# A change to a kernel

A Trainium2 kernel in raw Bass. Each change is traced through the code before it is run; then its result is given, and at the end why.

## The inputs

From the reference program:

~~~python
kernel_name = 'mk_flamingo_gated_d2_seqx_r8_daa9d4'
~~~

The reference program's inputs, by name, type and shape:

~~~text
x: float32 [16, 64, 256]
ctx_2048: float32 [16, 64, 256]
g_xattn: float32 [2]
g_ffn: float32 [2]
L0_xattn_ln_w: float32 [256]
L0_xattn_ln_b: float32 [256]
L0_xattn_wq: float32 [2048, 256]
L0_xattn_wq_scale: float32 []
L0_xattn_q_in_scale: float32 [256]
L0_xattn_wqx: float32 [2048, 256]
L0_xattn_wqx_scale: float32 []
L0_xattn_qx_in_scale: float32 [256]
L0_xattn_wk: float32 [1024, 256]
L0_xattn_wk_scale: float32 []
L0_xattn_k_in_scale: float32 [256]
L0_xattn_wv: float32 [1024, 256]
L0_xattn_wv_scale: float32 []
L0_xattn_v_in_scale: float32 [256]
L0_xattn_w_kv_x: float32 [2048, 256]
L0_xattn_qln_w: float32 [128]
L0_xattn_qln_b: float32 [128]
L0_xattn_kln_w: float32 [128]
L0_xattn_kln_b: float32 [128]
L0_xattn_qxln_w: float32 [128]
L0_xattn_qxln_b: float32 [128]
L0_xattn_kxln_w: float32 [128]
L0_xattn_kxln_b: float32 [128]
L0_xattn_wproj: float32 [256, 4096]
L0_xattn_proj_w_scale: float32 []
L0_xattn_proj_in_scale: float32 []
L0_xattn_proj_smooth: float32 [4096]
L0_ffn_router_w: float32 [32, 256]
L0_ffn_w_gate: float32 [32, 256, 96]
L0_ffn_w_up: float32 [32, 256, 96]
L0_ffn_w_down: float32 [32, 96, 256]
L1_xattn_gamma: float32 []
L1_ffn_gate_W_packed: int32 [2048, 128]
L1_ffn_gate_scales: float32 [2048, 8]
L1_ffn_up_W_packed: int32 [2048, 128]
L1_ffn_up_scales: float32 [2048, 8]
L1_ffn_down_W_packed: int32 [256, 1024]
L1_ffn_down_scales: float32 [256, 64]
~~~

## The kernel

This version passes the check below. Parts that the changes do not touch are left out, as marked.

~~~python
from contextlib import ExitStack
import numpy as np
import concourse.bass as bass
from concourse import mybir
ALU = mybir.AluOpType
ACT = mybir.ActivationFunctionType
AX = mybir.AxisListType
F32 = mybir.dt.float32
F32R = mybir.dt.float32r
BF16 = mybir.dt.bfloat16
U16 = mybir.dt.uint16
FP8 = mybir.dt.float8e4
I32 = mybir.dt.int32
P = 128
BATCH, SEQ, HID = 16, 64, 256
TOKENS = BATCH * SEQ
TILES = TOKENS // P
CH = HID // P
HEADS, GROUPS, HD = 16, 8, 128
HPG = HEADS // GROUPS
EPS = 1e-5
FP8_MAX = 448.0
V_LNW, V_LNB, V_IN, V_HLN, V_SMOOTH, V_SCALAR = 0, 2, 4, 12, 20, 52
S_WQ, S_WQX, S_WK, S_WV, S_PW, S_PI, S_GX0, S_GX1, S_GF0, S_GF1, S_GAMMA = range(V_SCALAR, V_SCALAR + 11)
N_VEC = V_SCALAR + 11
EXPERTS, EXPERT_ROWS = 32, 96
STEPS = 8
# ... lines 28 to 33 stand in the diff
            if ready is not None:
                dve.wait_ge(*ready(n))
            nc.vector.bn_stats(stats[:, n, :], x[:, n, :]).then_inc(stats_out, 1)
        for n in range(4 * f, 4 * f + 4):
            dve.wait_ge(stats_out, s0 + 4 * f + n + 1)
            nc.vector.bn_aggr(mv[:, n, :], stats[:, n, :]).then_inc(stats_out, 1)
def row_rstd(nc, pool, mv, rstd, half_neg, stats_in, s0, chain, c0, halves=(0, 1), twice=False):
    for f in halves:
        cols = slice(4 * f, 4 * f + 4)
# ... lines 43 to 46 left out
        nc.gpsimd.tensor_tensor(rstd[:, cols], rstd[:, cols], half_neg[:, cols], ALU.pow).then_inc(chain, 1)
def row_scale(nc, dve, x, h, mv, rstd, rstd_in, d0, done, halves=(0, 1)):
    for n in range(4 * halves[0], 4 * halves[-1] + 4):
        if n % 4 == 0:
            dve.wait_ge(rstd_in, d0 + 2 * (n // 4) + 2)
        nc.vector.tensor_scalar(h[:, n, :], x[:, n, :], mv[:, n, 0:1], rstd[:, n:n + 1],
                                ALU.subtract, ALU.mult).then_inc(done, 1)
# ... lines 54 to 59 left out
def gated_attention(nc, k, a):
    x, ident, vec, ps = k.x, k.ident, k.vec, k.ps
    with ExitStack() as st:
        sb = lambda name, shape, dt: st.enter_context(nc.sbuf_tensor(name, shape, dt))
        sem = lambda name: st.enter_context(nc.semaphore(name))
# ... lines 65 to 79 left out
        CENTRED = 6
# ... lines 81 to 94 left out
        mx = sb("mx", [P, 2, 8], F32)
        total = sb("total", [P, 2, 8], F32)
        probs = sb("probs", [P, 2, 8, SEQ], F32)
# ... lines 98 to 111 left out
        PROJ, S_BANK, PT_BANK, CAT_BANK = 0, 4, 5, 6
# ... lines 113 to 138 left out
        def _(pe):
# ... lines 140 to 193 left out
            def values(u, r):
                pe.wait_ge(s["pt_copied"], 2 * u + r + 1)
                if r == 0:
                    pe.wait_ge(s["v_copied"], 4 * u + 4)
                    if u > 0:
                        pe.wait_ge(s["out_added"], 2 * u)
                else:
                    pe.wait_ge(s["cat_taken0"], 2 * u + 2)
                col = (1 - r) * HD
                for pair in range(4):
                    for b in range(2):
                        rows = slice(64 * b, 64 * b + 64)
                        last = mm(ps[:, CAT_BANK + b, pair * P:pair * P + P], v_rows[rows, u % 3, pair, col:col + HD],
                                  pT[rows, pair, :], start=True, stop=True)
                        if pair == 3:
                            last.then_inc(s["pv_ready"], 1)
# ... lines 210 to 250 left out
            for q in range(4):
                pe.wait_ge(s["row_normed"], 2 * q + 2)
                for c in range(CH):
                    for t in range(2):
                        last = nc.tensor.transpose(ps[:, ROW_BANKS[q], c * 256 + t * P:c * 256 + t * P + P],
                                                   h_rows[:, 2 * q + t, c * P:c * P + P], ident[:])
                last.then_inc(s["rows_turned"], 1)
# ... lines 258 to 263 stand in the diff
                act.wait_ge(s["wt_centred"], CH * g + c + 1)
                for cols, kind in W_BLOCKS:
                    scale = 1.0 if kind is None else w_scale[:, CH * kind + c:CH * kind + c + 1]
                    last = nc.scalar.activation(wt_hi[:, g % 2, c, cols], w_in[:, c, cols], ACT.Copy, scale=scale)
# ... lines 268 to 274 left out
            def squares(h, i):
                n = 4 * h + i
                act.wait_ge(s["proj_ready"], n + 1)
                if n >= 2:
                    act.wait_ge(s["rstd_step"], n - 1)
                    act.wait_ge(s["sq_done"], n - 1)
                for j in range(6):
                    bank = PROJ + 2 * (i % 2) + j // 4
                    last = nc.scalar.activation(square[:, i % 2, j, :], ps[:, bank, (j % 4) * P:(j % 4) * P + P], ACT.Square,
                                                scale=float(HD) ** -0.5, accum_out=sumsq[:, i % 2, j:j + 1])
                last.then_inc(s["sq_done"], 1)
            def copy_values(h, i):
                if h >= 3:
                    act.wait_ge(s["pv_ready"], 4 * (h - 3) + 4)
                nc.scalar.copy(v_rows[:, h % 3, i, :], ps[:, PROJ + 2 * (i % 2) + 1, 256:512]).then_inc(s["v_copied"], 1)
            def keys(h, i):
                t = 4 * (h % 2) + i
                act.wait_ge(s["tk_ready"], 4 * h + i + 1)
                if i % 2:
                    for r in range(2):
                        nc.scalar.activation(qT[:, r, 2 * t:2 * t + 2].rearrange("p b h s -> p h b s"),
                                             ps[:, PROJ + 2, 256 * r:256 * r + 256].rearrange("p (h b s) -> p h b s", h=HPG, b=2),
                                             ACT.Identity, bias=vec[:, V_HLN + 2 * r + 1:V_HLN + 2 * r + 2],
                                             scale=vec[:, V_HLN + 2 * r:V_HLN + 2 * r + 1])
# ... lines 299 to 314 left out
            def exponent(u, r):
                act.wait_ge(s["shifted"], 2 * u + r + 1)
                nc.scalar.activation(probs[:, r], probs[:, r], ACT.Exp, scale=float(HD) ** -0.5).then_inc(s["exp_done"], 1)
# ... lines 318 to 592 left out
class TurnedNorm:
    def __init__(self, nc, k, st, name, interleaved):
        sb = lambda n, shape, dt: st.enter_context(nc.sbuf_tensor(name + n, shape, dt))
        sem = lambda n: st.enter_context(nc.semaphore(name + n))
        self.nc, self.k, self.interleaved = nc, k, interleaved
# ... lines 598 to 601 left out
        self.stats_done, self.rstd_step, self.normed, self.turned, self.high, self.low = [
            sem(n) for n in ("stats_done", "rstd_step", "row_normed", "rows_turned", "h_high", "h_low")]
    def vector_stats(self, dve, halves=(0, 1)):
        row_stats(self.nc, dve, self.k.x, self.stats, self.mv, self.stats_done, 0, halves=halves)
# ... lines 606 to 609 left out
    def vector_low(self, dve):
        nc, k = self.nc, self.k
        for j in range(2 * CH):
            half, c = divmod(j, CH)
            cols = slice(half * 512, half * 512 + 512)
            dve.wait_ge(self.high, j + 1)
            nc.vector.tensor_tensor(k.hT_lo[:, c, cols], k.ps[:, j, :], k.hT_hi[:, c, cols].bitcast(F32), ALU.subtract
                                    ).then_inc(self.low, 1)
    def tensor(self, pe):
# ... lines 619 to 624 stand in the diff
                src = rows.rearrange("p (j c) -> p c j", c=CH)[:, c, :] if self.interleaved else rows[:, c * P:c * P + P]
                last = nc.tensor.transpose(k.ps[:, j, t * P:t * P + P], src, k.ident[:])
            last.then_inc(self.turned, 1)
    def scalar(self, act):
        nc, k = self.nc, self.k
        for j in range(2 * CH):
            half, c = divmod(j, CH)
            act.wait_ge(self.turned, j + 1)
            nc.scalar.copy(k.hT_hi[:, c, half * 512:half * 512 + 512], k.ps[:, j, :]).then_inc(self.high, 1)
C_HEADS, C_DIM, C_PARTS = 8, 8, 4
C_ROWS = C_DIM * C_PARTS
C_GROUP = P // C_ROWS
class Context:
    def __init__(self, nc, k, a, st):
# ... lines 639 to 670 stand in the diff
        nc.gpsimd.memset(self.mx[:], 0.0)
# ... lines 672 to 679 stand in the diff
        self.nc, self.k, self.a = nc, k, a
        E = EXPERTS
        self.r_rows = sb("r_rows", [P, CH, E], F32)
# ... lines 683 to 685 left out
        self.probs = sb("probs", [P, TILES, E], F32)
        self.rest = sb("rest", [P, TILES, E], F32)
        self.parts = sb("parts", [P, TILES, 3, E], BF16)
        self.col = sb("col", [P, TILES], F32)
        self.top = sb("top", [P, TILES, 8], F32)
        (self.r_in, self.split, self.logits_ready, self.shifted, self.exp_done, self.chain_step, self.parts_ready, self.rw_turned,
         self.rw_copied) = [st.enter_context(nc.semaphore("route_" + n)) for n in (
             "r_in", "split", "logits_ready", "shifted", "exp_done", "chain_step", "parts_ready", "rw_turned", "rw_copied")]
    def sync(self, sp):
        sp.dma_start(self.r_rows[:], self.a["router"]).then_inc(self.r_in, 16)
    def tensor_logits(self, pe):
        nc, k, E = self.nc, self.k, EXPERTS
        pe.wait_ge(self.split, 2)
# ... lines 699 to 711 left out
    def scalar_exponent(self, act):
        act.wait_ge(self.shifted, 1)
        self.nc.scalar.activation(self.probs[:], self.probs[:], ACT.Exp).then_inc(self.exp_done, 1)
# ... lines 715 to 725 left out
        nc, probs, rest, top, col, parts, step = self.nc, self.probs, self.rest, self.top, self.col, self.parts, self.chain_step
# ... lines 727 to 758 left out
class FourBitWeights:
    WALL = 6 * 2 * P
    def __init__(self, nc, k, a, st):
        sb = lambda n, shape, dt: st.enter_context(nc.sbuf_tensor("ffn_" + n, shape, dt))
# ... lines 763 to 768 left out
        self.spread = sb("spread", [P, 3, HID], U16)
        self.mag = sb("mag", [P, 3, HID], U16)
        self.sign = sb("sign", [P, 3, HID], U16)
        self.values = sb("values", [P, 3, HID], U16)
        self.s = {n: st.enter_context(nc.semaphore("ffn_" + n))
                  for n in ("w_in0", "w_in1", "unpack", "w_ready", "w_hi_done", "w_lo_done")}
        self.turn = TurnedNorm(nc, k, st, "ffn_", interleaved=True)
    def arrived(self, eng, j, b):
        eng.wait_ge(self.s[f"w_in{b}"], 32 * (j + 1))
    def load(self, sp, j, b):
        sp.dma_start(self.codes[:, b], self.a["codes"][2 * j + b]).then_inc(self.s[f"w_in{b}"], 16)
        sp.dma_start(self.w_scales[:, b], self.a["code_scales"][2 * j + b]).then_inc(self.s[f"w_in{b}"], 16)
    def unpack(self, dve, j, b, part, free):
# ... lines 782 to 786 left out
        if part == 0:
# ... lines 788 to 792 left out
            nc.vector.tensor_scalar(self.mag[:], self.spread[:], 2, 0x1C1C, ALU.logical_shift_left, ALU.bitwise_and).then_inc(s["unpack"], 1)
# ... lines 794 to 797 left out
        for nibble in range(2):
            last = nc.vector.scalar_tensor_tensor(
                self.w_all[:, b, :].rearrange("p (a c n) -> p a c n", a=3, c=2)[:, :, nibble, :],
                self.values[:].bitcast(FP8).rearrange("p a (n c) -> p a c n", c=2)[:, :, nibble, :], 64.0,
# ... lines 802 to 808 stand in the diff
        self.unpack(dve, 0, 0, 1, False)
        self.turn.vector_rows(dve, halves=(0,))
    def scalar_ahead(self, act):
        act.wait_ge(self.s["w_ready"], 1)
        self.nc.scalar.copy(self.w_hi[:, 0, :], self.w_all[:, 0, :]).then_inc(self.s["w_hi_done"], 1)
    def gpsimd_ahead(self, pool):
        self.turn.gpsimd(pool, halves=(0,))
        pool.wait_ge(self.s["w_hi_done"], 1)
        for piece in range(0, self.WALL, LOW_PIECE):
            cols = slice(piece, piece + LOW_PIECE)
# ... lines 819 to 821 left out
def gated_mlp(nc, k, a, name, moe, gain):
    NBLK = 3 if moe else 2
    STEPS = 8
    WG, WD = NBLK * P, NBLK * HID
    WALL = 2 * CH * WG + WD
    ps, x, ident = k.ps, k.x, k.ident
    func = ACT.Silu if moe else ACT.Gelu_apprx_tanh
    G_BANK, U_BANK, R_BANK, OUT = 0, 1, 2, 4
    with ExitStack() as st:
        sb = lambda n, shape, dt: st.enter_context(nc.sbuf_tensor(name + n, shape, dt))
        sem = lambda n: st.enter_context(nc.semaphore(name + n))
# ... lines 833 to 845 left out
        turn = TurnedNorm(nc, k, st, name, interleaved=False) if moe else k.ffn.turn
# ... lines 847 to 853 left out
        def _(sp):
# ... lines 855 to 872 left out
            if not moe:
                out_rows = k.out.rearrange("b s d -> (b s) d").rearrange("(n p) d -> p n d", p=P)
                for q in range(TILES // 2):
                    sp.wait_ge(s["x_updated"], q + 1)
                    sp.dma_start(out_rows[:, 2 * q:2 * q + 2, :], x[:, 2 * q:2 * q + 2, :]).then_inc(s["stored"], 16)
                sp.wait_ge(s["stored"], 16 * (TILES // 2))
        @block.gpsimd
        def _(pool):
            nc.gpsimd.memset(zero[:], 0.0).then_inc(s["zeroed"], 1)
            def low(j, b, free):
                pool.wait_ge(s["w_hi_done"], 2 * j + b + 1)
                for piece in range(0, WALL, LOW_PIECE):
                    cols = slice(piece, piece + LOW_PIECE)
# ... lines 886 to 895 left out
            with pool.Fori(1, STEPS // 2) as j:
                low(j, 0, True)
                low(j, 1, True)
# ... lines 899 to 904 stand in the diff
                mm(ps[:, OUT + o, :], zero[:, 0:P], zero[:], start=True, stop=False, skip_group_check=True)
            def half_block(j, b, blk, half, first=False):
                v = 2 * NBLK * (2 * j + b) + 2 * blk + half
# ... lines 908 to 910 left out
                for sem_free, sem_ready, bank, base in (("act_done", "g_ready", G_BANK, 0), (used, "u_ready", U_BANK, CH * WG)):
# ... lines 912 to 914 left out
                    for n, (c, w, h) in enumerate(steps):
                        col = base + c * WG + blk * P
                        last = mm(ps[:, bank, :], w[:, b, col:col + P], h[:, c, tokens], start=(n == 0), stop=(n == len(steps) - 1))
                    last.then_inc(s[sem_ready], 1)
                if moe:
# ... lines 920 to 925 stand in the diff
                        pe.wait_ge(s["inner_done"], v)
                    mm(ps[:, R_BANK, :], pick[:, b, blk * P:blk * P + P], k.rwT[:, tokens], start=True, stop=True
                       ).then_inc(s["r_ready"], 1)
            def down(j, b, blk, half):
                v = 2 * NBLK * (2 * j + b) + 2 * blk + half
                pe.wait_ge(s["in_lo_done"], v + 1)
                for o in range(CH):
                    for w, h in ((w_hi, in_hi), (w_lo, in_hi), (w_hi, in_lo)):
                        col = 2 * CH * WG + blk * HID + o * P
# ... lines 935 to 947 left out
            pe.wait_ge(turn.low, 2 * CH)
# ... lines 949 to 954 left out
            for j in range(2 * CH):
                half, o = divmod(j, CH)
                pe.wait_ge(s["out_copied"], j + 1)
                for t in range(4 * half, 4 * half + 4):
                    bank = t // 2
# ... lines 960 to 1020 left out
        def _(dve):
# ... lines 1022 to 1063 left out
            for q in range(TILES // 2):
                dve.wait_ge(s["turned"], q + 1)
                rows = x[:, 2 * q:2 * q + 2, :].rearrange("p t o -> p (t o)")
# ... lines 1067 to 1070 left out
    k.context = Context(nc, k, a, k.context_stack)
    with ExitStack() as st:
        sb = lambda n, shape, dt: st.enter_context(nc.sbuf_tensor("moe_" + n, shape, dt))
# ... lines 1074 to 1079 left out
        sb = lambda n, shape, dt: st.enter_context(nc.sbuf_tensor("ffn_" + n, shape, dt))
# ... lines 1081 to 1083 left out
    k.late_stack.close()
    k.context_stack.close()
def channel_attention(nc, k, a):
    x, ident, vec, ps = k.x, k.ident, k.vec, k.ps
# ... lines 1088 to 1117 stand in the diff
        @block.sync
        def _(sp):
            k.ffn.load(sp, 0, 0)
            k.ffn.load(sp, 0, 1)
# ... lines 1122 to 1358 stand in the diff
    with ExitStack() as ctx:
        sb = lambda name, shape, dt: ctx.enter_context(nc.sbuf_tensor(name, shape, dt))
        k.x = sb("x_rows", [P, TILES, HID], F32)
        k.ident = sb("ident", [P, P], F32)
        k.vec = sb("vec", [P, N_VEC], F32)
        k.gain = sb("gain", [P, 4], F32)
        k.eps = sb("eps", [P, 8], F32)
        k.half_neg = sb("half_neg", [P, 8], F32)
        k.ps = ctx.enter_context(nc.psum_tensor("ps", [P, 8, 512], F32))
        for stage in stages:
            stage(nc, k, a)
def pack_vectors(v):
    col = lambda n: np.ascontiguousarray(np.asarray(v[n]).reshape(-1, P).T)
    row = lambda n, i=0: np.broadcast_to(np.asarray(v[n]).reshape(-1)[i], (P, 1))
# ... lines 1373 to 1380 left out
    return np.ascontiguousarray(np.concatenate(parts, axis=1))
def lay_out(inputs):
    v = {n: np.asarray(x) for n, x in inputs.items()}
    arrays = {"x": v["x"], "ctx": v["ctx_2048"], "vec": pack_vectors(v)}
    arrays["ident"] = np.eye(P, dtype=np.float32)
    by_group = lambda n, heads: v["L0_xattn_" + n].reshape(-1, GROUPS, heads * HD, CH, P).transpose(0, 1, 4, 3, 2)
    blocks = [by_group("wq", HPG)[0], by_group("wqx", HPG)[0], by_group("wk", 1)[0], *by_group("w_kv_x", 1), by_group("wv", 1)[0]]
    arrays["wt"] = np.concatenate(blocks, axis=3)
    arrays["wp"] = v["L0_xattn_wproj"].reshape(HID, 2, GROUPS, HPG, HD).transpose(2, 4, 1, 3, 0).reshape(GROUPS, HD, 2 * HPG, HID)
# ... lines 1390 to 1402 stand in the diff
    arrays["minus"] = minus
    arrays["router"] = v["L0_ffn_router_w"].T.reshape(CH, P, EXPERTS).transpose(1, 0, 2)
    wide = [v[n].reshape(STEPS, EXPERTS // STEPS, CH, P, EXPERT_ROWS).transpose(0, 3, 2, 1, 4).reshape(STEPS, P, -1)
# ... lines 1406 to 1408 left out
    rows = np.arange(EXPERTS * EXPERT_ROWS) // EXPERT_ROWS
# ... lines 1410 to 1419 left out
def kernel(**inputs):
# ... lines 1421 to 1423 left out
    arrays = lay_out(inputs)
# ... lines 1425 to 1429 left out
~~~

## The check

Each version is built for the chip and then run in the instruction-level simulator with its race detector on. The run must end, and the outputs must be finite and agree with the reference within bounds. A version can fail by a data race, a semaphore race, a deadlock, NaN or inf, wrong values, a read of memory that it has not written, or a refusal by the build. The simulator fills memory that was never written with NaN and refuses most reads of bytes that still belong to an earlier tile.

## Change 1, to the kernel above

~~~diff
--- before.py
+++ after.py
@@ -28,6 +28,10 @@
 LOW_PIECE = 384
 class Core:
     pass
+def keep_busy(nc, k, bank, count):
+    for _ in range(count):
+        nc.tensor.matmul(k.ps[:, bank, :].rearrange("p (r n) -> p r n", r=4), k.ident[:],
+                         k.ident[:].unsqueeze(1).broadcast_to([P, 4, P]), start=True, stop=True)
 def row_stats(nc, dve, x, stats, mv, stats_out, s0, ready=None, halves=(0, 1)):
     for f in halves:
         for n in range(4 * f, 4 * f + 4):
@@ -258,6 +262,7 @@
             pe.wait_ge(s["c_low"], CH)
             for h in range(UNITS + 2):
                 step(h)
+            keep_busy(nc, k, 2, 3)
         @block.scalar
         def _(act):
             def weights_high(g, c):
@@ -619,6 +624,8 @@
         nc, k = self.nc, self.k
         for j in range(2 * CH):
             half, c = divmod(j, CH)
+            if self.interleaved and j == CH:
+                keep_busy(nc, k, 7, 2)
             pe.wait_ge(self.normed, 4 * half + 4)
             for t in range(4):
                 rows = self.h[:, half * 4 + t, :]
@@ -639,32 +646,34 @@
         sb = lambda n, shape, dt: st.enter_context(nc.sbuf_tensor("context_" + n, shape, dt))
         self.nc, self.k, self.a = nc, k, a
         self.rows = sb("rows", [P, TILES, HID], F32)
-        self.hi = sb("hi", [P, TILES, HID], F32R)
-        self.lo = sb("lo", [P, TILES, HID], F32R)
-        self.spread_in = sb("spread_in", [P, 16, P], F32)
+        self.split = sb("split", [P, BATCH, HID], F32R)
+        self.turned = sb("turned", [P, CH, TOKENS], F32)
+        self.spread_in = sb("spread_in", [P, 4, P], F32)
         self.minus_in = sb("minus_in", [P, 2, P], F32)
-        self.spread = sb("spread", [P, 16, P], F32R)
+        self.spread = sb("spread", [P, 4, P], F32R)
         self.minus = sb("minus", [P, 2, P], F32R)
         self.mx = sb("mx", [P, CH, P], F32)
-        self.vmask = sb("vmask", [P, 2, CH, C_HEADS, 2 * C_ROWS], F32)
-        self.rows_in, self.spread_arrived, self.minus_arrived, self.high, self.zeroed = [
-            st.enter_context(nc.semaphore("context_" + n)) for n in ("rows_in", "spread_arrived", "minus_arrived", "high", "zeroed")]
+        self.vmask = sb("vmask", [P, 2, CH, C_HEADS, C_ROWS], F32)
+        self.rows_in, self.spread_arrived, self.minus_arrived, self.turned_in, self.high, self.zeroed = [
+            st.enter_context(nc.semaphore("context_" + n))
+            for n in ("rows_in", "spread_arrived", "minus_arrived", "turned_in", "high", "zeroed")]
     def sync(self, sp):
         a = self.a
         sp.dma_start(self.rows[:], a["ctx"].rearrange("b s d -> (b s) d").rearrange("(n p) d -> p n d", p=P)).then_inc(self.rows_in, 16)
         sp.dma_start(self.spread_in[:], a["spread"]).then_inc(self.spread_arrived, 16)
         sp.dma_start(self.minus_in[:], a["minus"]).then_inc(self.minus_arrived, 16)
+        sp.dma_start(self.turned[:], a["ctxT"]).then_inc(self.turned_in, 16)
     def scalar(self, act):
         act.wait_ge(self.rows_in, 16)
-        self.nc.scalar.copy(self.hi[:], self.rows[:]).then_inc(self.high, 1)
+        split_high(self.nc.scalar.copy, self.split, self.rows, 0, TILES, self.high)
     def scalar_constants(self, act):
         act.wait_ge(self.spread_arrived, 16)
         self.nc.scalar.copy(self.spread[:], self.spread_in[:])
         act.wait_ge(self.minus_arrived, 16)
         self.nc.scalar.copy(self.minus[:], self.minus_in[:])
     def vector(self, dve):
-        dve.wait_ge(self.high, 1)
-        self.nc.vector.tensor_tensor(self.lo[:], self.rows[:], self.hi[:].bitcast(F32), ALU.subtract)
+        dve.wait_ge(self.high, 2)
+        split_low(self.nc, self.split, self.rows, 0, TILES, None)
     def gpsimd(self, pool):
         nc = self.nc
         nc.gpsimd.memset(self.vmask[:], 0.0).then_inc(self.zeroed, 1)
@@ -672,8 +681,18 @@
         pool.wait_ge(self.zeroed, 1)
         for par in range(2):
             for head in range(C_HEADS):
-                col = C_ROWS + head % C_GROUP * C_DIM
-                nc.gpsimd.memset(self.vmask[:, par, :, head, col:col + C_DIM], 1.0)
+                col = 2 * C_DIM + head // 2 % 2
+                nc.gpsimd.memset(self.vmask[:, par, :, head, col:col + 1], 1.0)
+def split_high(copy, split, rows, first, last, done):
+    for par in range(2):
+        dst = split[0:64].rearrange("p (n b) f -> p n b f", b=2)[:, first:last, par]
+        copy(dst, rows[64 * par:64 * par + 64, first:last]).then_inc(done, 1)
+def split_low(nc, split, rows, first, last, done):
+    for par in range(2):
+        pairs = split[:].rearrange("p (n b) f -> p n b f", b=2)[:, first:last, par]
+        low = nc.vector.tensor_tensor(pairs[64:128], rows[64 * par:64 * par + 64, first:last], pairs[0:64].bitcast(F32), ALU.subtract)
+        if done is not None:
+            low.then_inc(done, 1)
 class Router:
     def __init__(self, nc, k, a, st):
         sb = lambda n, shape, dt: st.enter_context(nc.sbuf_tensor("route_" + n, shape, dt))
@@ -802,7 +821,7 @@
                 self.w_scales[:, b], ALU.mult, ALU.mult)
         last.then_inc(s["w_ready"], 1)
     def vector_stats_ahead(self, dve, x_done):
-        dve.wait_ge(x_done, 8)
+        dve.wait_ge(x_done, TILES // 2)
         self.turn.vector_stats(dve, halves=(0,))
     def vector_ahead(self, dve):
         self.unpack(dve, 0, 0, 0, False)
@@ -899,6 +918,7 @@
         @block.tensor
         def _(pe):
             mm = nc.tensor.matmul
+            keep_busy(nc, k, G_BANK, 5 if moe else 2)
             turn.tensor(pe)
             pe.wait_ge(s["zeroed"], 1)
             for o in range(2 * CH):
@@ -920,6 +940,7 @@
                     if blk == 0 and half == 0:
                         pe.wait_ge(s[f"pick_in{b}"], 16 * (j + 1))
                     if first:
+                        keep_busy(nc, k, R_BANK, 3)
                         router.tensor_turn(pe)
                         pe.wait_ge(router.rw_copied, 1)
                     else:
@@ -1088,30 +1109,43 @@
     k.late_stack = ExitStack()
     k.ffn = FourBitWeights(nc, k, a, k.late_stack)
     with ExitStack() as st:
-        sb = lambda n, shape, dt: st.enter_context(nc.sbuf_tensor("ca_" + n, shape, dt))
-        sem = lambda n: st.enter_context(nc.semaphore("ca_" + n))
-        h_hi = sb("h_hi", [P, TILES, HID], F32R)
-        h_lo = sb("h_lo", [P, TILES, HID], F32R)
-        cT = sb("cT", [P, CH, TOKENS], F32)
+        sb = lambda name, shape, dt: st.enter_context(nc.sbuf_tensor("ca_" + name, shape, dt))
+        sem = lambda name: st.enter_context(nc.semaphore("ca_" + name))
         gain = sb("gain", [P, 1], F32)
         h = sb("h", [P, TILES, HID], F32)
         stats = sb("stats", [P, TILES, 6], F32)
         mv = sb("mv", [P, TILES, 2], F32)
         rstd = sb("rstd", [P, TILES], F32)
-        c_rows, c_hi, c_lo = k.context.rows, k.context.hi, k.context.lo
+        split = sb("split", [P, BATCH, HID], F32R)
+        c_split, cT = k.context.split, k.context.turned
         spread, minus, mx, vmask = k.context.spread, k.context.minus, k.context.mx, k.context.vmask
-        qk_rows = sb("qk_rows", [P, 2, 2, 2, HID], F32R)
-        mT = sb("mT", [P, HID], F32R)
-        probs = sb("probs", [P, 4, 512], F32)
-        inv = sb("inv", [P, HID], F32)
+        qk_rows = sb("qk_rows", [P, 3, 2, 2, HID], F32R)
+        mT = sb("mT", [P, 2, HID], F32R)
+        probs = sb("probs", [P, C_HEADS, 512], F32)
+        turned = sb("turned", [P, HID], F32)
+        inv = sb("inv", [P, HID // 32, 2], F32)
+        weighed = sb("weighed", [P, HID], F32)
         part = sb("part", [P, HID], F32)
-        s = {n: sem(n) for n in ("stats_done", "rstd_step", "row_normed", "c_turned", "c_copied", "h_high", "rest_high", "h_low", "gain_ready",
-                                 "rep_ready", "rep_copied", "a_ready", "a_reduced", "mt_ready", "mt_copied", "b_ready",
-                                 "exp_done", "pv_done", "values_set", "inverted", "weighed", "out_taken")}
-        A_BANK, B_BANK, REP_BANK, MT_BANK = 0, 2, 5, 6
-        OUT_BANK = (4, 7)
+        s = {n: sem(n) for n in ("stats_done", "rstd_step", "row_normed", "h_high", "rest_high", "h_low", "rest_low", "gain_ready",
+                                 "a_ready", "a_taken", "b_ready", "b_taken", "pv_done", "values_set",
+                                 "out_taken", "inverted", "scaled", "turned_back", "weighed")}
+        A_BANK, B_BANK, OUT_BANK = 0, 4, 7
+        PAIRS = C_HEADS // 2
+        FIRST_TILES = 2
         block = st.enter_context(nc.Block())
-        LAST = BATCH // 2 - 1
+        def a_use(b, what):
+            return (PAIRS + 1) * b + what
+        TURN = PAIRS
+        b_use = {}
+        for b, group in ((0, 0), (0, 1), (1, 0), (1, 1)):
+            b_use["rows", b, group] = len(b_use)
+        for b in range(BATCH):
+            for kind, what in (("rows", 0), ("head", 0), ("head", 1), ("head", 2), ("head", 3), ("head", 4), ("head", 5),
+                               ("rows", 1), ("head", 6), ("head", 7)):
+                if kind == "head":
+                    b_use[kind, b, what] = len(b_use)
+                elif b + 2 < BATCH:
+                    b_use[kind, b + 2, what] = len(b_use)
         def cut(head):
             group, j = divmod(head, C_GROUP)
             return group, slice(C_ROWS * j, C_ROWS * j + C_ROWS)
@@ -1122,237 +1156,237 @@
         @block.tensor
         def _(pe):
             mm = nc.tensor.matmul
-            def replicate(i, par, group, first=False):
-                if not first:
-                    pe.wait_ge(s["rep_copied"], 2 * (2 * i + par) + group)
-                for which, (hi, lo) in enumerate(((h_hi, h_lo), (c_hi, c_lo))):
-                    for part_of, src in enumerate((hi, lo)):
-                        last = mm(ps[:, REP_BANK, which * HID:which * HID + HID],
-                                  spread[:, ((par * 2 + group) * 2 + which) * 2 + part_of, :], src[:, i, :],
-                                  start=(part_of == 0), stop=(part_of == 1))
-                last.then_inc(s["rep_ready"], 1)
-            def row_scores(i, par, pair, first=False):
-                b = 2 * i + par
+            def replicate(b, group):
+                n = b_use["rows", b, group]
+                if n >= 3:
+                    pe.wait_ge(s["b_taken"], n - 2)
+                if 2 <= b < 2 * FIRST_TILES and group == 0:
+                    pe.wait_ge(s["h_low"], b // 2 * 2 + 2)
+                elif b >= 2 * FIRST_TILES and group == 0:
+                    pe.wait_ge(s["rest_low"], 2)
+                for which, src in enumerate((split, c_split)):
+                    last = mm(ps[:, B_BANK + n % 3, which * HID:which * HID + HID], spread[:, 2 * group + which, :], src[:, b, :],
+                              start=True, stop=True)
+                last.then_inc(s["b_ready"], 1)
+            def row_scores(b, pair):
+                n = a_use(b, pair)
                 if pair % 2 == 0:
-                    pe.wait_ge(s["rep_copied"], 2 * b + pair // 2 + 1)
-                if not first:
-                    pe.wait_ge(s["a_reduced"], 4 * b + pair)
+                    pe.wait_ge(s["b_taken"], b_use["rows", b, pair // 2] + 1)
+                if n >= 2:
+                    pe.wait_ge(s["a_taken"], n - 1)
+                for qt in range(CH):
+                    for e in range(2):
+                        group, rows = cut(2 * pair + e)
+                        last = mm(ps[:, A_BANK + 2 * (n % 2) + e, qt * HID:qt * HID + HID], qk_rows[rows, b % 3, group, 0, qt * P:qt * P + P],
+                                  qk_rows[rows, b % 3, group, 1, :], start=True, stop=True)
+                last.then_inc(s["a_ready"], 1)
+            def turn_maxima(b):
+                n = a_use(b, TURN)
+                pe.wait_ge(s["a_taken"], n - 1)
+                for _ in range(2):
+                    mm(ps[:, A_BANK + 2 * (n % 2) + 1, :], spread[:, 0, :], c_split[:, 0:2, :].rearrange("p b f -> p (b f)"),
+                       start=True, stop=True)
+                pe.wait_ge(s["a_taken"], n)
+                for qt in range(CH):
+                    last = nc.tensor.transpose(ps[:, A_BANK + 2 * (n % 2), qt * P:qt * P + P], mx[:, qt, :], ident[:])
+                last.then_inc(s["a_ready"], 1)
+            def column_scores(b, pair):
+                n = b_use["head", b, 2 * pair]
+                if pair == 0:
+                    pe.wait_ge(s["a_taken"], a_use(b, TURN) + 1)
+                pe.wait_ge(s["b_taken"], n - 1)
                 for e in range(2):
                     group, rows = cut(2 * pair + e)
-                    for qt in range(CH):
-                        last = mm(ps[:, A_BANK + e, qt * HID:qt * HID + HID], qk_rows[rows, par, group, 0, qt * P:qt * P + P],
-                                  qk_rows[rows, par, group, 1, :], start=True, stop=True)
-                last.then_inc(s["a_ready"], 1)
-            def turn_maxima(i, par, first=False):
-                b = 2 * i + par
-                pe.wait_ge(s["a_reduced"], 4 * b + 4)
-                if not first:
-                    pe.wait_ge(s["mt_copied"], b)
-                for qt in range(CH):
-                    last = nc.tensor.transpose(ps[:, MT_BANK, qt * P:qt * P + P], mx[:, qt, :], ident[:])
-                last.then_inc(s["mt_ready"], 1)
-            def column_scores(i, par, pair, first=False):
-                n = C_HEADS * (2 * i + par) + 2 * pair
-                if pair == 0:
-                    pe.wait_ge(s["mt_copied"], 2 * i + par + 1)
-                if not (first and par == 0 and pair == 0):
-                    pe.wait_ge(s["exp_done"], n)
-                for e in range(2):
-                    group, rows = cut(2 * pair + e)
-                    mm(ps[:, B_BANK + e, :].rearrange("p (c n) -> p c n", c=CH), minus[rows, group, :],
-                       mT[rows, :].unsqueeze(1).broadcast_to([C_ROWS, CH, HID]), start=True, stop=False)
+                    mm(ps[:, B_BANK + (n + e) % 3, :].rearrange("p (c n) -> p c n", c=CH), minus[rows, group, :],
+                       mT[rows, b % 2, :].unsqueeze(1).broadcast_to([C_ROWS, CH, HID]), start=True, stop=False)
                 for c in range(CH):
                     for e in range(2):
                         group, rows = cut(2 * pair + e)
-                        last = mm(ps[:, B_BANK + e, c * HID:c * HID + HID], qk_rows[rows, par, group, 1, c * P:c * P + P],
-                                  qk_rows[rows, par, group, 0, :], start=False, stop=(c == CH - 1))
+                        last = mm(ps[:, B_BANK + (n + e) % 3, c * HID:c * HID + HID], qk_rows[rows, b % 3, group, 1, c * P:c * P + P],
+                                  qk_rows[rows, b % 3, group, 0, :], start=False, stop=(c == CH - 1))
                         if c == CH - 1:
                             last.then_inc(s["b_ready"], 1)
-            def weigh(i, par, pair, first=False):
-                pe.wait_ge(s["exp_done"], C_HEADS * (2 * i + par) + 2 * pair + 2)
-                if pair == 0:
-                    pe.wait_ge(s["values_set"], 2 * i + par + 1)
-                    if not first:
-                        pe.wait_ge(s["out_taken"], 2 * i + par - 1)
+            def weigh(b, turn):
+                pe.wait_ge(s["b_taken"], b_use["head", b, 4 * turn + 3] + 1)
+                if turn == 0:
+                    pe.wait_ge(s["values_set"], b + 1)
+                    if b > 0:
+                        pe.wait_ge(s["out_taken"], b)
                 for c in range(CH):
-                    for e in range(2):
-                        last = mm(ps[64 * e:64 * e + 64, OUT_BANK[par], 0:HID], vmask[:, par, c, pair + 4 * e, :],
-                                  probs[:, (2 * pair + e) % 4, c * HID:c * HID + HID],
-                                  start=(pair == 0 and c == 0), stop=(pair == C_HEADS // 2 - 1 and c == CH - 1))
-                        if c == CH - 1:
-                            last.then_inc(s["pv_done"], 1)
-            def batch(i, par, first=False, scores_after=True, rows_after=True):
-                ni, npar = (i, 1) if par == 0 else (i + 1, 0)
-                for pair in range(C_HEADS // 2):
-                    if scores_after:
-                        row_scores(ni, npar, pair)
-                    column_scores(i, par, pair, first)
-                    if pair == 0 and scores_after:
-                        replicate(ni, npar, 1)
-                    if pair == 2 and rows_after:
-                        if first:
-                            pe.wait_ge(s["h_low"], 2)
-                        replicate(i + 1, par, 0)
-                    if pair >= 1:
-                        weigh(i, par, pair - 1, first)
-                if scores_after:
-                    turn_maxima(ni, npar)
-                weigh(i, par, C_HEADS // 2 - 1, first)
-            for j in range(2 * CH):
-                half, c = divmod(j, CH)
-                for t in range(4):
-                    last = nc.tensor.transpose(ps[:, j, t * P:t * P + P], c_rows[:, half * 4 + t, c * P:c * P + P], ident[:])
-                last.then_inc(s["c_turned"], 1)
-            pe.wait_ge(s["h_low"], 1)
-            replicate(0, 0, 0, first=True)
-            replicate(0, 0, 1)
-            pe.wait_ge(s["c_copied"], 2 * CH)
-            for pair in range(4):
-                row_scores(0, 0, pair, first=(pair == 0))
-                if pair == 0:
-                    replicate(0, 1, 0)
-            turn_maxima(0, 0, first=True)
-            batch(0, 0, first=True)
-            batch(0, 1, first=True)
-            with pe.Fori(1, LAST) as i:
-                batch(i, 0)
-                batch(i, 1)
-            batch(LAST, 0, rows_after=False)
-            batch(LAST, 1, scores_after=False, rows_after=False)
+                    for quarter in range(4):
+                        t, e = divmod(quarter, 2)
+                        last = mm(ps[32 * quarter:32 * quarter + 32, OUT_BANK, 0:HID], vmask[:, b % 2, c, 2 * turn + t + 4 * e, :],
+                                  probs[:, 4 * turn + quarter, c * HID:c * HID + HID],
+                                  start=(turn == 0 and c == 0), stop=(turn == 1 and c == CH - 1))
+                last.then_inc(s["pv_done"], 1)
+            keep_busy(nc, k, OUT_BANK, 5)
+            pe.wait_ge(s["h_low"], 2)
+            replicate(0, 0)
+            replicate(0, 1)
+            row_scores(0, 0)
+            replicate(1, 0)
+            row_scores(0, 1)
+            replicate(1, 1)
+            for pair in range(2, PAIRS):
+                row_scores(0, pair)
+                keep_busy(nc, k, OUT_BANK, 1)
+            turn_maxima(0)
+            row_scores(1, 0)
+            for b in range(BATCH):
+                if b + 2 < BATCH:
+                    replicate(b + 2, 0)
+                if b + 1 < BATCH:
+                    row_scores(b + 1, 1)
+                column_scores(b, 0)
+                if b + 1 < BATCH:
+                    row_scores(b + 1, 2)
+                column_scores(b, 1)
+                if b > 0:
+                    weigh(b - 1, 1)
+                if b + 1 < BATCH:
+                    row_scores(b + 1, 3)
+                column_scores(b, 2)
+                if b + 2 < BATCH:
+                    replicate(b + 2, 1)
+                weigh(b, 0)
+                if b + 1 < BATCH:
+                    turn_maxima(b + 1)
+                if b + 2 < BATCH:
+                    row_scores(b + 2, 0)
+                column_scores(b, 3)
+            weigh(BATCH - 1, 1)
         @block.scalar
         def _(act):
-            def take_rows(i, par, group):
-                act.wait_ge(s["rep_ready"], 2 * (2 * i + par) + group + 1)
-                nc.scalar.copy(qk_rows[:, par, group].rearrange("p w n -> p (w n)"), ps[:, REP_BANK, :]).then_inc(s["rep_copied"], 1)
-            def batch(i, par, first=False, scores_after=True, rows_after=True):
-                ni, npar = (i, 1) if par == 0 else (i + 1, 0)
-                for head in range(C_HEADS):
-                    n = C_HEADS * (2 * i + par) + head
-                    act.wait_ge(s["b_ready"], n + 1)
-                    if not (first and head < 4):
-                        act.wait_ge(s["pv_done"], n - 3)
-                    nc.scalar.activation(probs[:, head % 4, :], ps[:, B_BANK + head % 2, :], ACT.Exp,
-                                         scale=float(C_DIM) ** -0.5).then_inc(s["exp_done"], 1)
-                    if head == 1 and scores_after:
-                        take_rows(ni, npar, 1)
-                    if head == 5 and rows_after:
-                        take_rows(i + 1, par, 0)
-            for j in range(2 * CH):
-                half, c = divmod(j, CH)
-                act.wait_ge(s["c_turned"], j + 1)
-                nc.scalar.copy(cT[:, c, half * 512:half * 512 + 512], ps[:, j, :]).then_inc(s["c_copied"], 1)
-            act.wait_ge(s["row_normed"], 1)
-            nc.scalar.copy(h_hi[:, 0], h[:, 0]).then_inc(s["h_high"], 1)
-            for par, group in ((0, 0), (0, 1), (1, 0)):
-                take_rows(0, par, group)
-            batch(0, 0, first=True)
-            batch(0, 1)
-            with act.Fori(1, LAST) as i:
-                batch(i, 0)
-                batch(i, 1)
-            batch(LAST, 0, rows_after=False)
-            batch(LAST, 1, scores_after=False, rows_after=False)
+            def take_rows(b, group):
+                n = b_use["rows", b, group]
+                act.wait_ge(s["b_ready"], n + 1)
+                nc.scalar.copy(qk_rows[:, b % 3, group].rearrange("p w n -> p (w n)"), ps[:, B_BANK + n % 3, :]).then_inc(s["b_taken"], 1)
+            def exponent(b, head):
+                n = b_use["head", b, head]
+                act.wait_ge(s["b_ready"], n + 1)
+                if b > 0 and head % 4 == 0:
+                    act.wait_ge(s["pv_done"], 2 * (b - 1) + head // 4 + 1)
+                nc.scalar.activation(probs[:, head, :], ps[:, B_BANK + n % 3, :], ACT.Exp, scale=float(C_DIM) ** -0.5
+                                     ).then_inc(s["b_taken"], 1)
+            for t in range(FIRST_TILES):
+                act.wait_ge(s["row_normed"], t + 1)
+                split_high(nc.scalar.copy, split, h, t, t + 1, s["h_high"])
+            for b in range(2):
+                for group in range(2):
+                    take_rows(b, group)
+            for b in range(BATCH):
+                if b + 2 < BATCH:
+                    take_rows(b + 2, 0)
+                for head in range(6):
+                    exponent(b, head)
+                if b + 2 < BATCH:
+                    take_rows(b + 2, 1)
+                for head in range(6, C_HEADS):
+                    exponent(b, head)
             k.ffn.scalar_ahead(act)
         @block.gpsimd
         def _(pool):
-            def values(i, par, first=False):
-                if not first:
-                    pool.wait_ge(s["pv_done"], C_HEADS * (2 * i + par - 1))
-                flat = vmask[:, par].rearrange("p c h m -> p c (h m)")
+            def values(b):
+                if b >= 2:
+                    pool.wait_ge(s["pv_done"], 2 * (b - 1))
+                flat = vmask[:, b % 2].rearrange("p c h m -> p c (h m)")
                 for head in range(C_HEADS):
-                    col = head * 2 * C_ROWS + head % C_GROUP * C_DIM
-                    src = cT[:].rearrange("p c (n b m) -> p c n b m", b=2, m=64)[:, :, i, par, head * C_DIM:head * C_DIM + C_DIM]
+                    col = head * C_ROWS + head // 2 % 2 * C_DIM
+                    src = cT[:, :, 64 * b + head * C_DIM:64 * b + head * C_DIM + C_DIM]
                     last = nc.gpsimd.tensor_copy(flat[:, :, col:col + C_DIM], src)
                 last.then_inc(s["values_set"], 1)
             row_rstd(nc, pool, mv, rstd, k.half_neg, s["stats_done"], 0, s["rstd_step"], 0)
+            pool.wait_ge(k.context.turned_in, 16)
+            values(0)
+            values(1)
             pool.wait_ge(s["row_normed"], TILES)
-            nc.gpsimd.tensor_copy(h_hi[:, 1:TILES], h[:, 1:TILES]).then_inc(s["rest_high"], 1)
-            pool.wait_ge(s["c_copied"], 2 * CH)
-            values(0, 0, first=True)
-            values(0, 1, first=True)
-            with pool.Fori(1, LAST + 1) as i:
-                values(i, 0)
-                values(i, 1)
+            for par in range(2):
+                pool.wait_ge(*((s["values_set"], 2) if par == 0 else (s["rest_high"], 1)))
+                dst = split[0:64].rearrange("p (n b) f -> p n b f", b=2)[:, FIRST_TILES:TILES, par]
+                nc.gpsimd.tensor_copy(dst, h[64 * par:64 * par + 64, FIRST_TILES:TILES]).then_inc(s["rest_high"], 1)
+            pool.wait_ge(s["rest_high"], 2)
+            for b in range(2, BATCH):
+                values(b)
             k.ffn.gpsimd_ahead(pool)
         @block.vector
         def _(dve):
-            def maxima(i, par, pair):
-                b = 2 * i + par
-                dve.wait_ge(s["a_ready"], 4 * b + pair + 1)
-                if pair == 0 and not (isinstance(i, int) and i == 0 and par == 0):
-                    dve.wait_ge(s["mt_ready"], b)
+            def maxima(b, pair):
+                n = a_use(b, pair)
+                dve.wait_ge(s["a_ready"], n + 1)
                 group, j = divmod(2 * pair, C_GROUP)
                 dst = mx[:].rearrange("p q (j r) -> p j q r", j=C_GROUP)[:, j:j + 2, :, group]
-                nc.vector.tensor_reduce(dst, ps[:, A_BANK:A_BANK + 2, :].rearrange("p e (q l) -> p e q l", q=CH), AX.X, ALU.max
-                                        ).then_inc(s["a_reduced"], 1)
-            def take_maxima(i, par):
-                dve.wait_ge(s["mt_ready"], 2 * i + par + 1)
-                nc.vector.tensor_copy(mT[:], ps[:, MT_BANK, 0:HID]).then_inc(s["mt_copied"], 1)
-            def invert(i, par, part_of):
-                b = 2 * i + par
-                dve.wait_ge(s["pv_done"], C_HEADS * (b + 1))
-                cols = slice(part_of * P, part_of * P + P)
-                nc.vector.reciprocal(inv[:, cols], ps[:, OUT_BANK[par], cols]).then_inc(s["inverted"], 1)
-            def take_values(i, par):
-                b = 2 * i + par
-                dve.wait_ge(s["inverted"], CH * (b + 1))
-                for half in range(2):
-                    rows, sums = [slice(at, at + C_ROWS) for at in (64 * half, 64 * half + C_ROWS)]
-                    to = slice(64 * par + C_ROWS * half, 64 * par + C_ROWS * half + C_ROWS)
-                    last = nc.vector.scalar_tensor_tensor(part[to, :], ps[rows, OUT_BANK[par], 0:HID], gain[rows, 0:1], inv[sums, :],
+                bank = A_BANK + 2 * (n % 2)
+                nc.vector.tensor_reduce(dst, ps[:, bank:bank + 2, :].rearrange("p e (q l) -> p e q l", q=CH), AX.X, ALU.max
+                                        ).then_inc(s["a_taken"], 1)
+            def take_maxima(b):
+                n = a_use(b, TURN)
+                dve.wait_ge(s["a_ready"], n + 1)
+                nc.vector.tensor_copy(mT[:, b % 2], ps[:, A_BANK + 2 * (n % 2), 0:HID]).then_inc(s["a_taken"], 1)
+            def turn_values(b):
+                dve.wait_ge(s["pv_done"], 2 * (b + 1))
+                nc.vector.transpose(turned[:], ps[:, OUT_BANK, 0:HID]).then_inc(s["out_taken"], 1)
+            def invert(b):
+                dve.wait_ge(s["out_taken"], b + 1)
+                nc.vector.reciprocal(inv[:], turned[:].rearrange("p (b r) -> p b r", r=32)[:, :, 2 * C_DIM:2 * C_DIM + 2]
+                                     ).then_inc(s["inverted"], 1)
+            def scale_values(b):
+                dve.wait_ge(s["inverted"], b + 1)
+                to = slice(64 * (b % 2), 64 * (b % 2) + 64)
+                for t in range(2):
+                    rows = slice(64 * t, 64 * t + 64)
+                    dst = weighed[to, :].rearrange("p (b r t d) -> p t b r d", r=2, t=2, d=C_DIM)[:, t]
+                    src = turned[rows, :].rearrange("p (b h r d) -> p h b r d", h=2, r=2, d=C_DIM)[:, 0]
+                    last = nc.vector.scalar_tensor_tensor(dst, src, gain[rows, 0:1],
+                                                          inv[rows].unsqueeze(3).broadcast_to([64, HID // 32, 2, C_DIM]),
                                                           ALU.mult, ALU.mult)
-                last.then_inc(s["out_taken"], 1)
-            def add_values(i, par):
-                mine = slice(64 * par, 64 * par + 64)
-                dve.wait_ge(s["out_taken"], 2 * i + par + 1)
-                nc.vector.tensor_tensor(x[mine, i, :], x[mine, i, :], part[mine, :], ALU.add).then_inc(s["weighed"], 1)
-            def finish(i, par):
-                invert(i, par, 0)
-                invert(i, par, 1)
-                take_values(i, par)
-                add_values(i, par)
-            def batch(i, par, first=False, scores_after=True):
-                ni, npar = (i, 1) if par == 0 else (i + 1, 0)
-                done = (i - 1, 1) if par == 0 else (i, 0)
-                if not scores_after:
-                    finish(*done)
-                    return
-                maxima(ni, npar, 0)
-                if first:
-                    dve.wait_ge(s["rest_high"], 1)
-                    nc.vector.tensor_tensor(h_lo[:, 1:TILES], h[:, 1:TILES], h_hi[:, 1:TILES].bitcast(F32), ALU.subtract
-                                            ).then_inc(s["h_low"], 1)
-                else:
-                    invert(*done, 0)
-                maxima(ni, npar, 1)
-                if not first:
-                    invert(*done, 1)
-                maxima(ni, npar, 2)
-                if not first:
-                    take_values(*done)
-                maxima(ni, npar, 3)
-                take_maxima(ni, npar)
-                if not first:
-                    add_values(*done)
+                last.then_inc(s["scaled"], 1)
+            def turn_back(i):
+                dve.wait_ge(s["scaled"], 2 * i + 2)
+                nc.vector.transpose(part[:], weighed[:]).then_inc(s["turned_back"], 1)
+            def add_values(i):
+                dve.wait_ge(s["turned_back"], i + 1)
+                nc.vector.tensor_tensor(x[:, i, :], x[:, i, :], part[:], ALU.add).then_inc(s["weighed"], 1)
             row_stats(nc, dve, x, stats, mv, s["stats_done"], 0)
             nc.vector.tensor_scalar(gain[:], vec[:, S_GAMMA:S_GAMMA + 1], k.gain[:, 1:2], None, ALU.mult).then_inc(s["gain_ready"], 1)
             row_scale(nc, dve, x, h, mv, rstd, s["rstd_step"], 0, s["row_normed"])
-            dve.wait_ge(s["h_high"], 1)
-            nc.vector.tensor_tensor(h_lo[:, 0], h[:, 0], h_hi[:, 0].bitcast(F32), ALU.subtract).then_inc(s["h_low"], 1)
+            for t in range(FIRST_TILES):
+                dve.wait_ge(s["h_high"], 2 * t + 2)
+                split_low(nc, split, h, t, t + 1, s["h_low"])
             dve.wait_ge(s["gain_ready"], 1)
-            for pair in range(4):
-                maxima(0, 0, pair)
-            take_maxima(0, 0)
-            batch(0, 0, first=True)
-            batch(0, 1)
-            with dve.Fori(1, LAST) as i:
-                batch(i, 0)
-                batch(i, 1)
-            batch(LAST, 0)
-            k.ffn.vector_stats_ahead(dve, s["weighed"])
-            batch(LAST, 1, scores_after=False)
+            for pair in range(PAIRS):
+                maxima(0, pair)
+            take_maxima(0)
+            maxima(1, 0)
+            for b in range(BATCH):
+                if b == 1:
+                    dve.wait_ge(s["rest_high"], 2)
+                    split_low(nc, split, h, FIRST_TILES, TILES, s["rest_low"])
+                if b + 1 < BATCH:
+                    maxima(b + 1, 1)
+                    maxima(b + 1, 2)
+                if b == BATCH - 1:
+                    k.ffn.vector_stats_ahead(dve, s["weighed"])
+                if b > 0:
+                    turn_values(b - 1)
+                if b + 1 < BATCH:
+                    maxima(b + 1, 3)
+                if b > 0:
+                    invert(b - 1)
+                    scale_values(b - 1)
+                if b > 0 and b % 2 == 0:
+                    turn_back(b // 2 - 1)
+                if b + 1 < BATCH:
+                    take_maxima(b + 1)
+                if b > 0 and b % 2 == 0:
+                    add_values(b // 2 - 1)
+                if b + 2 < BATCH:
+                    maxima(b + 2, 0)
             k.ffn.vector_ahead(dve)
-            finish(LAST, 1)
+            turn_values(BATCH - 1)
+            invert(BATCH - 1)
+            scale_values(BATCH - 1)
+            turn_back(TILES - 1)
+            add_values(TILES - 1)
 def build(nc, a, out, stages):
     k = Core()
     k.out = out
@@ -1390,13 +1424,12 @@
     arrays["ctxT"] = v["ctx_2048"].reshape(TOKENS, CH, P).transpose(2, 1, 0)
     row = np.arange(P)
     head, product, channel = row // C_ROWS, row // C_DIM % C_PARTS, row % C_DIM
-    spread = np.zeros((P, 2, 2, 2, 2, P), np.float32)
-    for parity in range(2):
-        for group in range(2):
-            source = 64 * parity + (2 * group + head // 2 + C_GROUP * (head % 2)) * C_DIM + channel
-            for which, low in enumerate((product % 2, product // 2)):
-                spread[source, parity, group, which, low, row] = 1.0
-    arrays["spread"] = spread.reshape(P, 16, P)
+    spread = np.zeros((P, 2, 2, P), np.float32)
+    for group in range(2):
+        for which, low in enumerate((product % 2, product // 2)):
+            source = 64 * low + (2 * group + head // 2 + C_GROUP * (head % 2)) * C_DIM + channel
+            spread[source, group, which, row] = 1.0
+    arrays["spread"] = spread.reshape(P, 4, P)
     minus = np.zeros((P, 2, P), np.float32)
     for group in range(2):
         minus[group::C_ROWS, group, :] = -1.0
~~~

### Trace

1. Hunks in order.
- `keep_busy`: new matmul of `ident` by broadcast `ident` into a whole PSUM bank, no semaphore.
- `gated_attention`: three of them into bank 2 after the last `step(h)`.
- `TurnedNorm.tensor`: two into bank 7 when interleaved and `j == CH`.
- `Context`: `hi`/`lo` become `split` [P,16,256] F32R; new `turned` loaded from `ctxT` on `turned_in`; `spread` 4 columns; `vmask` narrowed.
- `vmask` ones at column `16 + head//2%2`; new `split_high`, `split_low`.
- `vector_stats_ahead` waits `TILES // 2`.
- `gated_mlp`: `keep_busy` into `G_BANK` and `R_BANK`.
- `channel_attention`: A banks 0-3, B banks 4-6, OUT 7; new counters; all four engine programs rewritten and unrolled.
- `lay_out`: `spread` rebuilt.

2. `split_low`, operand legality. The instruction is `tensor_tensor(pairs[64:128], rows[64 * par:64 * par + 64, first:last], pairs[0:64].bitcast(F32), ALU.subtract)`. `rows` is an SBUF tensor (`context_rows`, or `ca_h`), and `pairs` is a view of SBUF `split`. For par=0 both inputs start at partition 0. For par=1 in0 starts at partition 64 and in1 at partition 0. Is that legal? The Trainium skill, "VectorE: DVE Perf Modes", states that the compiler back end compares the start partitions of the SBUF inputs of `tensor_tensor` and refuses the instruction with NCC_IBIR297 when they differ; it also names such an instruction as the first half of a chip hang. The exemption there covers only `scalar_tensor_tensor` and `tensor_tensor_scan` with a pointer scalar in PSUM, which this is not. The old line `tensor_tensor(self.lo[:], self.rows[:], self.hi[:]...)` had both at 0. The old `take_values` mixed `gain[rows]` with `inv[sums]`, SBUF starts 0 and 32, in a `scalar_tensor_tensor`, and passed; this disagrees with a literal reading of the rule. There in0 lay in PSUM, so only one SBUF tensor input existed; whether the scalar is compared in that form is unclear, and this weakens the finding somewhat. Here two SBUF tensor streams differ, the central case of the rule. It is emitted in `Context.vector`, twice for t=0,1, and once at b=1: four such instructions. The check builds for the chip before simulating, so a refusal comes first.

3. `scale_values`: `src = turned[rows]`, `gain[rows]`, `inv[rows]` all start at `64*t`; only `dst` differs. Input patterns are partition plus three free dims. No mismatch among inputs. `add_values` uses all 128 partitions for `x` and `part`.

4. SBUF size. Context before: rows 8, hi 8, lo 8, spread pair 16, minus 2, mx 1, vmask 8 KiB. After: rows 8, split 16, turned 8, spread pair 4, vmask 4. That totals 51 before and 43 after. The `ca_` set loses 24 (h_hi, h_lo, cT), gains split 16, qk_rows +4, probs +8, small tiles about 2: growth about 6, offset by the Context shrink.

5. A counter. `a_use(b, what) = 5b + what`. PE order: (0,0..3)=0..3, turn(0)=4, (1,0)=5, then in trip b: (b+1,1..3), turn(b+1), (b+2,0). DVE consumes in the same order. `row_scores` n waits `a_taken >= n-1`, meaning use n-2, the same bank pair, has been read. `turn_maxima` waits `n-1` for its dummy matmuls into bank `2*(n%2)+1`, then `n`, so all four maxima are in `mx`. Does `maxima(b+1,0)` overwrite `mx` before the transposes read it? It waits `a_ready >= 5(b+1)+1`, given by a matmul issued after those transposes; the Trainium skill, "TensorE: Matmul & The Clock Gate", states matmuls end in program order. That holds the order.

6. B counter. Uses 0-3 are initial rows. Trip 0: rows(2,0)=4, heads 0-5=5..10, rows(2,1)=11, heads 6,7=12,13. Trip b<14 starts at 4+10b; trips 14, 15 hold 8 each, from 144 and 152, ending at 159. PE issue order matches: replicate, column 0,1,2, replicate, column 3. `replicate` n waits `n-2`, freeing use n-3. `column_scores` writes n and n+1 and waits `n-1`, freeing n-2 and n-3. For (0,0): n=5, wait 4; bank 4+5%3=6 last held use 2, bank 4 held use 3; both taken. The two heads use different row tiles and different banks.

7. Cycle check, trip 0 to 1. `exponent(1,0)` waits `pv_done >= 1`, from `weigh(0,0)` in trip 0. `exponent(1,4)` waits 2, from `weigh(0,1)`, issued after `column_scores(1,1)`; that one has n=17, waits `b_taken >= 16`, needing only head (1,0). `weigh(1,0)` waits `out_taken >= 1`; DVE `turn_values(0)` follows `maxima(2,2)`, whose `row_scores(2,2)` precedes. `row_scores(2,3)` waits for use n-2, `maxima(2,1)`, earlier on DVE. `replicate(4,0)` in trip 2 waits `rest_low >= 2`, given in DVE trip 1 after Pool's `rest_high`; Pool needs `row_normed` and `turned_in`. Last trip: `vector_stats_ahead` waits `weighed >= 4`, reached by b=8. No cycle appears.

8. `qk_rows` slot `b%3`: `take_rows(b+2,0)` overwrites batch b-1 group 0; its last readers, `column_scores(b-1,0..1)`, precede `replicate(b+2,0)` on PE, whose `b_ready` gates the copy. Group 1 likewise follows `column_scores(b-1,3)`. `mT[b%2]`: `take_maxima(b+1)` follows `turn_maxima(b+1)`, later than `column_scores(b-1,3)`. Both are ordered through PE completion.

9. OUT bank. `weigh` writes four quadrants, each with `start` on turn 0, c 0; the Trainium skill, "PSUM — Partial Sum Buffer", makes quadrants independent groups. Columns 0-7 or 8-15 carry values, 16/17 the sums; `vmask` values sit at `head*32 + head//2%2*8`, clear of the ones. `keep_busy(OUT_BANK)` runs only before `weigh(0,0)`.

10. DVE same-engine reuse. `turn_values(b)` rewrites `turned` after `scale_values(b-1)` read it, waiting only on `pv_done`; `invert` rewrites `inv`; `scale_values` rewrites `weighed` after `turn_back`. `turned_back` is waited in `add_values`, which closes `weighed`. For `turned` on odd batches `turn_back` waits `scaled`; after even batches no wait on `scaled` stands before the next `turn_values`. A possible race report, met only in simulation. The old code rewrote `inv` after waiting `out_taken` in `add_values`, so this gap is new.

11. `keep_busy` elsewhere. Bank 2 in `gated_attention` is `PROJ + 2`; some of its readers and `step(h)` are left out. Bank 7 inside `TurnedNorm.tensor` is OUT+3, zeroed later on PE. `R_BANK`=2 is also `TurnedNorm` bank j=2, read by `vector_low`; `pe.wait_ge(turn.low, 2 * CH)` is printed, its place relative to the first `half_block` is partly left out. The stage-start calls depend on block boundaries, which the printed lines do not define.

12. Weighing. The counters in steps 5-9 agree and no deadlock is found. Step 2 shows a `tensor_tensor` with SBUF inputs at partitions 64 and 0, present on every schedule and met at build time, ahead of any simulation. The unguarded reuse of `turned` in step 10 and the unseen readers in step 11 rank below it. The forecast is a refusal by the build, with a data race as second most likely.

Verdict before the run: the build refuses it (chance of passing: 14 in 100).

### Result

The version passed the check. It also gave the right result on a Trainium2 chip.

## Why change 1 passed

A near version failed with a data race:

~~~text
RaceCondition: Serialization hazard (Pool instruction with Q7 core 4 reading SBUF partitions 64-79 then Pool instruction with Q7 core 0 reading SBUF partitions 64-79): the earlier instruction is Pool instruction #263 and engine Pool is only synchronized with Pool instructions through #247 when the current instruction issues; two Q7 cores both reading, or both writing, the same 16 SBUF partitions at the same time can corrupt data and hang the Pool engine (seen on trn2 hardware). Make the Pool engine wait for the earlier instruction's completion before it issues the current one.
Earlier instruction:
[cut]
~~~

From that version to this one:

~~~diff
--- before.py
+++ after.py
@@ -1301,5 +1301,9 @@
             values(1)
             pool.wait_ge(s["row_normed"], TILES)
-            split_high(nc.gpsimd.tensor_copy, split, h, FIRST_TILES, TILES, s["rest_high"])
+            for par in range(2):
+                pool.wait_ge(*((s["values_set"], 2) if par == 0 else (s["rest_high"], 1)))
+                dst = split[0:64].rearrange("p (n b) f -> p n b f", b=2)[:, FIRST_TILES:TILES, par]
+                nc.gpsimd.tensor_copy(dst, h[64 * par:64 * par + 64, FIRST_TILES:TILES]).then_inc(s["rest_high"], 1)
+            pool.wait_ge(s["rest_high"], 2)
             for b in range(2, BATCH):
                 values(b)
~~~

The tightest place was the Pool program of `channel_attention`. The change gives Pool two copies into `split[0:64]`; the par=1 copy reads `h[64:128]`. With Q7 cores counted from the operand's start partition, core 0 reads partitions 64-79 there, while a 128-partition `values` copy has core 4 read them.

The near version called `split_high(nc.gpsimd.tensor_copy, ...)` behind `pool.wait_ge(s["row_normed"], TILES)` alone, a counter given by VectorE that says nothing about the completion of Pool's `values` copies. Its message names that shape: core 4, then core 0, both reading partitions 64-79, with Pool synchronized only through #247 while the earlier instruction is #263. The instruction text is cut, but the message fixes the order: the later instruction, with core 0 on partitions 64-79, is the par=1 copy, and the earlier one, with core 4, fits a `values` copy. The 16 instructions from #248 to #263 match the 16 copies of `values(0)` and `values(1)`. The rule comes from the message: two cores reading, or writing, the same 16 partitions need a completion wait. The Trainium skill, "GPSIMD Engine Reference", agrees that consecutive Pool instructions are no barrier between cores, but names only read after write.

This version chains completions: par=0 waits `values_set` ≥ 2, par=1 waits `rest_high` ≥ 1, and `pool.wait_ge(s["rest_high"], 2)` holds back `values(2)`.

The build accepted `split_low`'s inputs at partitions 64 and 0. This disagrees with the refusal that the Trainium skill, "VectorE: DVE Perf Modes", states; the chip run was right.

The trace in hindsight. Step 2 decided the forecast: "Here two SBUF tensor streams differ, the central case of the rule." It assumed that the NCC_IBIR297 refusal applies to this build, although it had found a counterexample in passing code: the old `take_values`, with `gain[rows, 0:1]` and `inv[sums, :]` at 0 and 32, pointer scalar in SBUF. It set that aside, and step 12 still called the refusal "met at build time".

No step examined Pool-to-Pool order; step 7 looked at Pool only for cycles, so the waits on `values_set` and `rest_high` went unexplained.

Step 10 was right that after an even batch no wait on `scaled` precedes the next `turn_values`, but it missed a chain through TensorE. `turn_values(b)` waits for `weigh(b, 1)`, which follows `column_scores(b + 1, 0)`; that one waits on `a_taken` for `take_maxima(b + 1)`, which VectorE issues after `scale_values(b - 1)`. The chain covers b up to 14; for b = 15 the lines between, in `k.ffn.vector_ahead`, are partly left out. The detector reported nothing. Step 4's totals of 51 and 43 hold, with minus 2 and mx 1 counted on both sides.

To carry over. When a change adds a Pool instruction whose operand starts at another partition than its neighbours' operands, check for a wait on Pool's own completion semaphore before and after it. When passing code already contradicts a documented build refusal, do not rank that refusal as certain.
